# Ternary weight scale: sum of absolute weights rebuilt as a tree of reductions, a transpose and a small matmul

A Trainium2 kernel in raw Bass, reviewed for correctness before it was run.

## The reference

~~~python
import numpy as np
import jax
import jax.numpy as jnp
def _softmax(x, axis=-1):
    return jax.nn.softmax(x, axis=axis)
def _gelu(x):
    return jax.nn.gelu(x, approximate=True)
def _silu(x):
    return jax.nn.silu(x)
def _sigmoid(x):
    return jax.nn.sigmoid(x)
def _layernorm(x, axis=-1, eps=1e-05):
    m = jnp.mean(x, axis=axis, keepdims=True)
    v = jnp.var(x, axis=axis, keepdims=True)
    return (x - m) / jnp.sqrt(v + eps)
def _scatter_add(tgt, idx, src, axis=0):
    return tgt.at[idx].add(src)
def _segment_sum(src, seg, n):
    return jax.ops.segment_sum(src, seg, n)
kernel_name = 'mk_seq_preln_d1_jaxref_r4_71c0b6'
def setup_inputs(seed: int=0):
    np.random.seed(seed)
    _w = jnp.asarray
    def _L0_attn_setup():
        import jax, jax.numpy as jnp
        import numpy as np
        D_MODEL = 256
        N_HEADS = 16
        N_KV_HEADS = 4
        HEAD_DIM = 64
        S = 4
        W = 64
        B = 2
        T = 512
        def _sink_mask(seq_len, sink, window):
            t = jnp.arange(seq_len)
            i = t[:, None]
            j = t[None, :]
            sink_band = j < min(sink, seq_len)
            window_band = j >= jnp.maximum(i - window + 1, 0)
            causal = j <= i
            return causal & (sink_band | window_band)
        key = jax.random.key(seed)
        ks = jax.random.split(key, 5)
        scale = 0.02
        X = jax.random.normal(ks[0], (B, T, D_MODEL), dtype=jnp.float32)
        Wq = jax.random.normal(ks[1], (D_MODEL, N_HEADS * HEAD_DIM), dtype=jnp.float32) * scale
        Wk = jax.random.normal(ks[2], (D_MODEL, N_KV_HEADS * HEAD_DIM), dtype=jnp.float32) * scale
        Wv = jax.random.normal(ks[3], (D_MODEL, N_KV_HEADS * HEAD_DIM), dtype=jnp.float32) * scale
        Wo = jax.random.normal(ks[4], (N_HEADS * HEAD_DIM, D_MODEL), dtype=jnp.float32) * scale
        return {'X': X, 'Wq': Wq, 'Wk': Wk, 'Wv': Wv, 'Wo': Wo}
    _L0_attn_in = _L0_attn_setup()
    def _L0_ffn_setup():
        import jax, jax.numpy as jnp
        import numpy as np
        LN_EPS = 1e-05
        def layer_norm(x, g, b):
            mu = jnp.mean(x, axis=-1, keepdims=True)
            var = jnp.mean(jnp.square(x - mu), axis=-1, keepdims=True)
            return (x - mu) * jax.lax.rsqrt(var + LN_EPS) * g + b
        def ternary_quant(w):
            scale = 1.0 / jnp.clip(jnp.mean(jnp.abs(w)), 1e-05)
            wq = jnp.clip(jnp.round(w * scale), -1.0, 1.0) / scale
            return w + jax.lax.stop_gradient(wq - w)
        key = jax.random.key(seed)
        ks = jax.random.split(key, 3)
        dim, hidden = (256, 1024)
        B, S = (8, 256)
        x = jax.random.normal(ks[0], (B, S, dim), dtype=jnp.float32)
        w1 = jax.random.normal(ks[1], (hidden, dim), dtype=jnp.float32) * 0.02
        w2 = jax.random.normal(ks[2], (dim, hidden), dtype=jnp.float32) * 0.02
        return {'x': x, 'ln1_g': jnp.ones((dim,), jnp.float32), 'ln1_b': jnp.zeros((dim,), jnp.float32), 'w1': w1, 'b1': jnp.zeros((hidden,), jnp.float32), 'ln2_g': jnp.ones((hidden,), jnp.float32), 'ln2_b': jnp.zeros((hidden,), jnp.float32), 'w2': w2, 'b2': jnp.zeros((dim,), jnp.float32)}
    _L0_ffn_in = _L0_ffn_setup()
    _d = {'L0_attn_X': _L0_attn_in['X'], 'L0_attn_Wq': _L0_attn_in['Wq'], 'L0_attn_Wk': _L0_attn_in['Wk'], 'L0_attn_Wv': _L0_attn_in['Wv'], 'L0_attn_Wo': _L0_attn_in['Wo'], 'L0_ffn_ln1_g': _L0_ffn_in['ln1_g'], 'L0_ffn_ln1_b': _L0_ffn_in['ln1_b'], 'L0_ffn_w1': _L0_ffn_in['w1'], 'L0_ffn_b1': _L0_ffn_in['b1'], 'L0_ffn_ln2_g': _L0_ffn_in['ln2_g'], 'L0_ffn_ln2_b': _L0_ffn_in['ln2_b'], 'L0_ffn_w2': _L0_ffn_in['w2'], 'L0_ffn_b2': _L0_ffn_in['b2']}
    _x0 = _d['L0_attn_X']
    _d['L0_attn_X'] = jax.random.normal(jax.random.fold_in(jax.random.key(seed), 1), (8, 512, 256), dtype=_x0.dtype)
    del _x0
    return _d
def reference(L0_attn_X, L0_attn_Wq, L0_attn_Wk, L0_attn_Wv, L0_attn_Wo, L0_ffn_ln1_g, L0_ffn_ln1_b, L0_ffn_w1, L0_ffn_b1, L0_ffn_ln2_g, L0_ffn_ln2_b, L0_ffn_w2, L0_ffn_b2):
    def _L0_attn_ref(X, Wq, Wk, Wv, Wo):
        import jax, jax.numpy as jnp
        import numpy as np
        D_MODEL = 256
        N_HEADS = 16
        N_KV_HEADS = 4
        HEAD_DIM = 64
        S = 4
        W = 64
        B = 2
        T = 512
        def _sink_mask(seq_len, sink, window):
            t = jnp.arange(seq_len)
            i = t[:, None]
            j = t[None, :]
            sink_band = j < min(sink, seq_len)
            window_band = j >= jnp.maximum(i - window + 1, 0)
            causal = j <= i
            return causal & (sink_band | window_band)
        b, t, _ = X.shape
        d = HEAD_DIM
        Q = (X @ Wq).reshape(b, t, N_HEADS, d)
        K = (X @ Wk).reshape(b, t, N_KV_HEADS, d)
        V = (X @ Wv).reshape(b, t, N_KV_HEADS, d)
        rep = N_HEADS // N_KV_HEADS
        K = jnp.repeat(K, rep, axis=2)
        V = jnp.repeat(V, rep, axis=2)
        scale = 1.0 / np.sqrt(d)
        logits = jnp.einsum('bthd,bshd->bhts', Q * scale, K)
        M = _sink_mask(t, S, W)[None, None]
        neg = jnp.finfo(logits.dtype).min
        masked = jnp.where(M, logits, neg)
        mx = jnp.max(masked, axis=-1, keepdims=True)
        exp = jnp.exp(masked - mx) * M.astype(logits.dtype)
        denom = jnp.maximum(jnp.sum(exp, axis=-1, keepdims=True), jnp.finfo(logits.dtype).tiny)
        P = exp / denom
        Y = jnp.einsum('bhts,bshd->bthd', P, V)
        return Y.reshape(b, t, N_HEADS * d) @ Wo
    def _L0_ffn_ref(x, ln1_g, ln1_b, w1, b1, ln2_g, ln2_b, w2, b2):
        import jax, jax.numpy as jnp
        import numpy as np
        LN_EPS = 1e-05
        def layer_norm(x, g, b):
            mu = jnp.mean(x, axis=-1, keepdims=True)
            var = jnp.mean(jnp.square(x - mu), axis=-1, keepdims=True)
            return (x - mu) * jax.lax.rsqrt(var + LN_EPS) * g + b
        def ternary_quant(w):
            scale = 1.0 / jnp.clip(jnp.mean(jnp.abs(w)), 1e-05)
            wq = jnp.clip(jnp.round(w * scale), -1.0, 1.0) / scale
            return w + jax.lax.stop_gradient(wq - w)
        h = layer_norm(x, ln1_g, ln1_b)
        h = jnp.einsum('bsd,hd->bsh', h, ternary_quant(w1)) + b1
        h = jax.nn.gelu(h, approximate=False)
        h = layer_norm(h, ln2_g, ln2_b)
        out = jnp.einsum('bsh,dh->bsd', h, ternary_quant(w2)) + b2
        return out
    x = L0_attn_X
    x = x + _L0_attn_ref(_layernorm(x, axis=-1), L0_attn_Wq, L0_attn_Wk, L0_attn_Wv, L0_attn_Wo)
    x = x + _L0_ffn_ref(_layernorm(x, axis=-1), L0_ffn_ln1_g, L0_ffn_ln1_b, L0_ffn_w1, L0_ffn_b1, L0_ffn_ln2_g, L0_ffn_ln2_b, L0_ffn_w2, L0_ffn_b2)
    return x
_drawn_inputs = setup_inputs
def setup_inputs(seed=0):
    import zlib
    import numpy as np
    out = dict(_drawn_inputs(seed))
    spreads = {'L0_ffn_ln1_g': (1.0, 0.2),
     'L0_ffn_ln1_b': (0.0, 0.1),
     'L0_ffn_b1': (0.0, 0.1),
     'L0_ffn_ln2_g': (1.0, 0.2),
     'L0_ffn_ln2_b': (0.0, 0.1),
     'L0_ffn_b2': (0.0, 0.1)}
    factors = {'L0_attn_Wq': 8.0, 'L0_attn_Wk': 8.0}
    for name, (base, spread) in spreads.items():
        noise = np.random.default_rng([zlib.crc32(name.encode()), seed]).standard_normal(out[name].shape)
        drawn = base * np.exp(spread * noise) if base else spread * noise
        out[name] = jnp.asarray(drawn.astype(out[name].dtype))
    for name, factor in factors.items():
        out[name] = (out[name] * factor).astype(out[name].dtype)
    return out
~~~

## The kernel before

This version passed the check below.

Parts that the change does not touch are left out, as marked.

~~~python
from contextlib import ExitStack
import concourse.bass as bass
from concourse import mybir
P = 128
F32 = mybir.dt.float32
F32R = mybir.dt.float32r
BF16 = mybir.dt.bfloat16
ALU = mybir.AluOpType
ACT = mybir.ActivationFunctionType
WINDOW = 64
SINK = 4
HD = 64
LN_EPS = 1e-5
MASKED = -1.0e30
TINY = 1.1754943508222875e-38
BIG = 3.0e38
def layer_kernel(nc, X, Wq, Wk, Wv, Wo, ln1_g, ln1_b, w1, b1, ln2_g, ln2_b, w2, b2, out):
    B, T, D = X.shape
    NH = Wq.shape[1] // HD
    NKV = Wk.shape[1] // HD
    REP = NH // NKV
    HID = w1.shape[0]
    NQ = T // P
    KD = D // P
    KF = HID // P
    KO = NH * HD // P
    KM = NKV * HD // P
    HALO = WINDOW + SINK
    KEYS = P + HALO
    EXT = NQ * KEYS
    HALF = EXT // 2
    UNITS = NQ * NKV
    SCALE = 1.0 / HD ** 0.5
# ... lines 34 to 37 left out
    with ctx:
        def sb(name, shape, dt=F32, scope=ctx):
            return scope.enter_context(nc.sbuf_tensor(name, shape, dt))
        def sem(name):
            return ctx.enter_context(nc.semaphore(name))
# ... lines 43 to 47 left out
        t1T = sb("t1T", [P, KD, HID], F32R)
        t2T = sb("t2T", [P, KF, D], F32R)
        bias1 = sb("bias1", [P, HID])
        bias2 = sb("bias2", [P, D])
        g1 = sb("g1", [P, KD])
        g2 = sb("g2", [P, KF])
        lnb1 = sb("lnb1", [P, KD])
        lnb2 = sb("lnb2", [P, KF])
        mask_first = sb("mask_first", [P, P])
        mask_rest = sb("mask_rest", [P, KEYS])
        ident = sb("ident", [P, P])
        ident_bf = sb("ident_bf", [P, P], BF16)
        ones = sb("ones", [P, P])
        neg_half = sb("neg_half", [P, NQ])
        wscale = sb("wscale", [P, 2])
        winv = sb("winv", [P, 2])
        gate = sb("gate", [P, 32])
        wsum = sb("wsum", [P, 2])
        wmean = sb("wmean", [P, 2])
        setup = ExitStack()
        with setup:
            st_wq = sb("st_wq", [P, KD, NH * HD], scope=setup)
            st_wk = sb("st_wk", [P, KD, NKV * HD], scope=setup)
            st_wv = sb("st_wv", [P, KD, NKV * HD], scope=setup)
            st_wo = sb("st_wo", [P, KO, D], scope=setup)
            st_w1 = sb("st_w1", [P, KF, D], scope=setup)
            st_w2 = sb("st_w2", [P, KD, HID], scope=setup)
            pos = sb("pos", [P, KF * D], BF16, scope=setup)
            neg = sb("neg", [P, KF * D], BF16, scope=setup)
            tern = sb("tern", [P, 2, KF * D], BF16, scope=setup)
        attn = ExitStack()
        with attn:
            stats = sb("stats", [P, NQ, 6], scope=attn)
            moments = sb("moments", [P, NQ, 2], scope=attn)
            var_eps = sb("var_eps", [P, NQ], scope=attn)
            rstd = sb("rstd", [P, NQ], scope=attn)
            xt_hi, xt_lo = (sb(f"xt_{s}", [P, KD, NQ, KEYS], F32R, attn) for s in ("hi", "lo"))
            q_hi, q_lo = (sb(f"q_{s}", [P, KO, T], F32R, attn) for s in ("hi", "lo"))
            k_hi, k_lo = (sb(f"k_{s}", [P, KM, EXT], F32R, attn) for s in ("hi", "lo"))
            ks_hi, ks_lo = (sb(f"ks_{s}", [P, KM, EXT], F32R, attn) for s in ("hi", "lo"))
            v_own = sb("v_own", [P, NQ, NKV, 2, HD], scope=attn)
            v_halo = sb("v_halo", [HALO, NQ - 1, NKV, 2, HD], scope=attn)
            scores = sb("scores", [P, 2, REP, KEYS], scope=attn)
            xn = scores[:, :, :, :].rearrange("p a j k -> p (a j k)")[:, 0:NQ * D]\
                .rearrange("p (n d) -> p n d", n=NQ)
            probs = sb("probs", [P, 2, REP, KEYS], scope=attn)
            neg_max = sb("neg_max", [P, 2, REP], scope=attn)
            row_sum = sb("row_sum", [P, 2, REP], scope=attn)
            row_rec = sb("row_rec", [P, 2, REP], scope=attn)
# ... lines 97 to 100 left out
        with ffn:
# ... lines 102 to 114 left out
            h_moments = sb("h_moments", [P, NQ, 2], scope=ffn)
            h_var = sb("h_var", [P, NQ], scope=ffn)
            h_rstd = sb("h_rstd", [P, NQ], scope=ffn)
            ht_hi, ht_lo = (sb(f"ht_{s}", [P, KF, T], F32R, ffn) for s in ("hi", "lo"))
        psum = ExitStack()
        with psum:
            ps_score = [psum.enter_context(nc.psum_tensor(f"ps_score{i}", [P, 512], F32)) for i in range(2)]
            ps_job = [psum.enter_context(nc.psum_tensor(f"ps_job{i}", [P, 512], F32)) for i in range(2)]
            ps_pt_own = psum.enter_context(nc.psum_tensor("ps_pt_own", [P, 512], F32))
            ps_pt_halo = psum.enter_context(nc.psum_tensor("ps_pt_halo", [P, 512], F32))
            ps_y = [psum.enter_context(nc.psum_tensor(f"ps_y{i}", [P, 512], F32)) for i in range(2)]
        psum_ffn = ExitStack()
        with psum_ffn:
            ps_z = [psum_ffn.enter_context(nc.psum_tensor(f"ps_z{i}", [P, 1024], F32)) for i in range(2)]
            ps_t = [psum_ffn.enter_context(nc.psum_tensor(f"ps_t{i}", [P, 512], F32)) for i in range(2)]
            ps_o = [psum_ffn.enter_context(nc.psum_tensor(f"ps_o{i}", [P, 512], F32)) for i in range(2)]
        x_loaded = sem("x_loaded")
        w_loaded = [sem(f"w_loaded{i}") for i in range(4)]
        pool_consts = sem("pool_consts")
        masks_ready = sem("masks_ready")
        hi_ready = sem("hi_ready")
        sums_ready = sem("sums_ready")
        total_ready = sem("total_ready")
        dve_step = sem("dve_step")
        tern_ready = sem("tern_ready")
        tern_T = sem("tern_T")
        tT_ready = sem("tT_ready")
        bias_mm = sem("bias_mm")
        setup_done = sem("setup_done")
        dve_chain = sem("dve_chain")
        var_ready = sem("var_ready")
        rstd_ready = sem("rstd_ready")
        xn_ready = sem("xn_ready")
        job_mm = sem("job_mm")
        job_hi = sem("job_hi")
        job_free = sem("job_free")
        ext_ready = sem("ext_ready")
        k_swapped = sem("k_swapped")
        score_mm = sem("score_mm")
        score_free = sem("score_free")
        exp_done = sem("exp_done")
        rec_chain = sem("rec_chain")
        rec_ready = sem("rec_ready")
# ... lines 158 to 179 left out
        JOBS = KD + 2 * KM + NQ + KO + NQ
        J_K, J_V = KD, KD + 2 * KM
        J_Q = J_V + NQ
        J_O = J_Q + KO
        assert JOBS % 2 == 0
        T_JOBS = KD + KF
        assert T_JOBS % 2 == 0
        PAIRS = 2 * UNITS
        HALOS = UNITS - NKV
        block = ctx.enter_context(nc.Block())
        @block.sync
        def _(sp):
            sp.dma_start(st_w1[:, :, :], w1.rearrange("(n p) d -> p n d", p=P)).then_inc(w_loaded[1], 16)
            sp.dma_start(st_w2[:, :, :], w2.rearrange("(n p) h -> p n h", p=P)).then_inc(w_loaded[2], 16)
            with nc.allow_non_contiguous_dma(reason="per-partition vectors of the layer norms"):
                sp.dma_start(g1[:, :], ln1_g.rearrange("(k p) -> p k", p=P)).then_inc(w_loaded[3], 16)
# ... lines 196 to 214 left out
        def _(pool):
            def pool_gate():
                pool.tensor_tensor(gate[:, 0:1], ones[:, 0:1], ones[:, 0:1], ALU.mult)
            n = [0]
            def link(ins):
                n[0] += 1
                ins.then_inc(pool_consts, 1)
                pool.wait_ge(pool_consts, n[0])
            pool.memset(ones[:, :], 1.0)
            pool.memset(neg_half[:, :], -0.5)
            for m in (ident, ident_bf):
                link(pool.memset(m[:, :], 0.0))
                link(pool.affine_select(out=m[:, :], in_=m[:, :], compare_op=ALU.not_equal, fill=1.0,
                                        base=0, pattern=[[-1, P]], channel_multiplier=1))
            for m in (mask_first, mask_rest):
                link(pool.memset(m[:, :], 0.0))
                link(pool.affine_select(out=m[:, 0:P], in_=m[:, 0:P], compare_op=ALU.is_ge, fill=MASKED,
                                        base=0, pattern=[[-1, P]], channel_multiplier=1))
                lo = SINK if m is mask_first else 0
                link(pool.affine_select(out=m[:, lo:P], in_=m[:, lo:P], compare_op=ALU.is_ge, fill=MASKED,
                                        base=lo + WINDOW - 1, pattern=[[1, P - lo]], channel_multiplier=-1))
            link(pool.affine_select(out=mask_rest[:, P:P + WINDOW], in_=mask_rest[:, P:P + WINDOW],
                                    compare_op=ALU.is_ge, fill=MASKED, base=-1, pattern=[[1, WINDOW]],
                                    channel_multiplier=-1))
            pool.memset(wsum[:, :], 0.0).then_inc(masks_ready, 1)
            pool.wait_ge(setup_done, 1)
            for xt in (xt_hi, xt_lo):
                for k in range(KD):
                    pool.memset(xt[:, k, 0, P:KEYS].bitcast(F32), 0.0)
            with pool.Fori(0, B) as b:
                pool.wait_ge(var_ready, b + 1)
                pool.tensor_tensor(rstd[:, :], var_eps[:, :], neg_half[:, :], ALU.pow).then_inc(rstd_ready, 1)
                pool.wait_ge(job_free, b * JOBS + (2 + KD))
                pool_gate()
                for k in range(KD):
                    for xt in (xt_hi, xt_lo):
                        pool.tensor_copy(xt[:, k, 1:NQ, P:P + WINDOW], xt[:, k, 0:NQ - 1, WINDOW:P])
                        last = pool.tensor_copy(xt[:, k, 1:NQ, P + WINDOW:KEYS],
                                                xt[:, k, 0:1, 0:SINK].to_broadcast([P, NQ - 1, SINK]))
                last.then_inc(ext_ready, 1)
                for u in range(UNITS):
                    w = P if u < NKV else KEYS
                    pool.wait_ge(rec_ready, b * UNITS + (2 + u + 1))
                    pool.tensor_tensor(probs[:, u % 2, :, 0:w], probs[:, u % 2, :, 0:w],
                                       row_rec[:, u % 2, :].unsqueeze(2).to_broadcast([P, REP, w]), ALU.mult)\
                        .then_inc(probs_ready, 1)
            with pool.Fori(0, B) as c:
                pool.wait_ge(f_pow_in, c * (2 + NQ) + 1)
                pool.tensor_tensor(f_r1[:, :], f_var[:, :], neg_half[:, :], ALU.pow).then_inc(f_pow_out, 1)
                pool.wait_ge(f_pow_in, c * (2 + NQ) + 2)
                pool.tensor_tensor(f_r2[:, :], f_var2[:, :], neg_half[:, :], ALU.pow).then_inc(f_pow_out, 1)
                pool.wait_ge(o_free, c * NQ + 2)
                pool.tensor_tensor(f_xb[:, :, :], x_all[:, bass.ds(c * NQ, NQ), :],
                                   bias2[:, :].unsqueeze(1).to_broadcast([P, NQ, D]), ALU.add)\
                    .then_inc(f_pool, 1)
                for t in range(NQ):
                    pool.wait_ge(f_pow_in, c * (2 + NQ) + (3 + t))
                    pool.tensor_tensor(h_rstd[:, t:t + 1], h_var[:, t:t + 1], neg_half[:, 0:1], ALU.pow)\
                        .then_inc(f_pow_out, 1)
                    pool.wait_ge(f_pow_out, c * (2 + NQ) + (3 + t))
                    pool_gate()
                    pool.tensor_scalar(hid[:, t, :], hid[:, t, :], h_moments[:, t, 0:1], h_rstd[:, t:t + 1],
                                       ALU.subtract, ALU.mult).then_inc(hn_ready, 1)
        @block.scalar
        def _(act):
            for dst, src in ((st_wq, Wq), (st_wk, Wk), (st_wv, Wv), (st_wo, Wo)):
                act.dma_start(dst[:, :, :], src.rearrange("(k p) n -> p k n", p=P)).then_inc(w_loaded[0], 16)
            act.wait_ge(masks_ready, 1)
            act.wait_ge(w_loaded[1], 16)
            act.activation(pos[:, :], st_w1[:, :, :].rearrange("p n d -> p (n d)"), ACT.Abs,
                           accum_out=wsum[:, 0:1]).then_inc(sums_ready, 1)
            act.wait_ge(w_loaded[2], 16)
            act.activation(neg[:, :], st_w2[:, :, :].rearrange("p n d -> p (n d)"), ACT.Abs,
                           accum_out=wsum[:, 1:2]).then_inc(sums_ready, 1)
            act.wait_ge(w_loaded[0], 64)
            for hi, src in ((wq_hi, st_wq), (wk_hi, st_wk), (wv_hi, st_wv), (wo_hi, st_wo)):
                act.activation(hi[:, :, :], src[:, :, :], ACT.Copy).then_inc(hi_ready, 1)
            act.wait_ge(setup_done, 1)
            def hi_part(b, job, dst, src, scale=1.0):
                act.wait_ge(job_mm, b * JOBS + (job + 1))
                act.activation(dst, src, ACT.Copy, scale=scale).then_inc(job_hi, 1)
            def exps(b, u):
                w = P if u < NKV else KEYS
                act.wait_ge(score_free, b * PAIRS + (2 + 2 * u + 2))
                act.wait_ge(rec_ready, b * UNITS + (u + 1))
                act.wait_ge(pt_mm, b * UNITS + (u + 1))
                for j in range(REP):
                    last = act.activation(probs[:, u % 2, j, 0:w], scores[:, u % 2, j, 0:w], ACT.Exp,
                                          bias=neg_max[:, u % 2, j:j + 1], scale=-1.0,
                                          accum_out=row_sum[:, u % 2, j:j + 1])
                last.then_inc(exp_done, 1)
            def copy_pt(b, u):
                act.wait_ge(pt_mm, b * UNITS + (2 + u + 1))
                act.wait_ge(y_mm, b * UNITS + (u + 1))
                act.activation(pt_own[:, u % 2, :], ps_pt_own[:, :], ACT.Copy).then_inc(pt_own_done, 1)
            def y_hi_part(b, u):
                qb, g = divmod(u, NKV)
                act.wait_ge(y_mm, b * UNITS + (2 + u + 1))
                if g == 0:
                    act.wait_ge(job_mm, b * JOBS + (J_O + qb))
                for half in range(2):
                    rows = slice(half * HD, (half + 1) * HD)
                    src = ps_y[u % 2][rows, :].rearrange("p (m h q) -> p m h q", m=2, h=2)[:, :, half, :]
                    last = act.activation(y_hi[rows, 2 * g:2 * g + 2, :], src, ACT.Copy)
                last.then_inc(y_hi_done, 1)
            with act.Fori(0, B) as b:
                for k in range(KD):
                    hi_part(b, k, xt_hi[:, k, :, 0:P], ps_job[k % 2][:, :].rearrange("p (n t) -> p n t", n=NQ))
                for i in range(2 * KM):
                    m, h = divmod(i, 2)
                    hi_part(b, J_K + i, k_hi[:, m, h * HALF:(h + 1) * HALF], ps_job[(J_K + i) % 2][:, 0:HALF])
                for m in range(KO):
                    hi_part(b, J_Q + m, q_hi[:, m, :], ps_job[(J_Q + m) % 2][:, :], scale=SCALE)
                for s in range(UNITS + 3):
                    if s < UNITS:
# ... lines 330 to 332 left out
                    if 0 <= s - 3 < UNITS:
                        y_hi_part(b, s - 3)
            act.wait_ge(job_free, 2 + B * JOBS)
            with act.Fori(0, B) as c:
                def t_hi_part(job, dst, gain):
                    act.wait_ge(t_mm, c * T_JOBS + (job + 1))
                    act.activation(dst, ps_t[job % 2][:, :], ACT.Copy, scale=gain).then_inc(t_hi, 1)
                for k in range(KD):
                    t_hi_part(k, fx_hi[:, k, :], g1[:, k:k + 1])
                for t in range(NQ):
                    act.wait_ge(z_free, c * NQ + (2 + t + 1))
                    act.activation(hid[:, t, :], hid[:, t, :], ACT.Gelu).then_inc(gelu_done, 1)
                for k in range(KF):
                    t_hi_part(KD + k, ht_hi[:, k, :], g2[:, k:k + 1])
        @block.vector
        def _(dve):
            def dve_gate(i=0):
                dve.memset(gate[:, 1 + i:2 + i], 0.0)
            for i, (s, n) in enumerate(((job_free, 2), (score_free, 2), (exp_done, 2), (rec_ready, 2), (probs_ready, 2),
                         (pt_mm, 2), (pt_own_done, 1), (pt_halo_done, 1), (y_mm, 2), (y_free, 2),
                         (t_free, 2), (z_free, 2), (o_free, 2), (x_loaded, 16), (stored, 16))):
                dve.memset(gate[:, 8 + i:9 + i], 0.0).then_inc(s, n)
            steps = [0]
            def link(ins):
                steps[0] += 1
                ins.then_inc(dve_step, 1)
                dve.wait_ge(dve_step, steps[0])
            dve.wait_ge(total_ready, 1)
            link(dve.tensor_scalar(wmean[:, :], ps_job[0][:, 0:2], 1.0 / (HID * D), 1e-5, ALU.mult, ALU.max))
            link(dve.reciprocal(wscale[:, :], wmean[:, :]))
            link(dve.reciprocal(winv[:, :], wscale[:, :]))
            for i, st in enumerate((st_w1, st_w2)):
                flat = st[:, :, :].rearrange("p n d -> p (n d)")
                link(dve.tensor_scalar(pos[:, :], flat, wscale[:, i:i + 1], 0.5, ALU.mult, ALU.is_gt))
                link(dve.tensor_scalar(neg[:, :], flat, wscale[:, i:i + 1], -0.5, ALU.mult, ALU.is_lt))
                dve.tensor_tensor(tern[:, i, :], pos[:, :], neg[:, :], ALU.subtract).then_inc(tern_ready, 1)
                dve.wait_ge(tern_ready, i + 1)
            for i, (lo, hi, src) in enumerate(((wq_lo, wq_hi, st_wq), (wk_lo, wk_hi, st_wk),
                                               (wv_lo, wv_hi, st_wv), (wo_lo, wo_hi, st_wo))):
                dve.wait_ge(hi_ready, i + 1)
                last = dve.tensor_tensor(lo[:, :, :], src[:, :, :], hi[:, :, :].bitcast(F32), ALU.subtract)
            for i, dst in enumerate((t1T[:, 0, :], t1T[:, 1, :],
                                     t2T[:, 0:KF // 2, :].rearrange("p k d -> p (k d)"),
                                     t2T[:, KF // 2:KF, :].rearrange("p k d -> p (k d)"))):
                dve.wait_ge(tern_T, i + 1)
                dve.tensor_copy(dst, (ps_score + ps_y)[i][:, :].bitcast(BF16)).then_inc(tT_ready, 1)
            dve.wait_ge(w_loaded[3], 96)
            dve.wait_ge(bias_mm, 1)
            for h in range(2):
                dve.scalar_tensor_tensor(out=bias1[:, 512 * h:512 * h + 512], in0=(ps_pt_own, ps_pt_halo)[h][:, :],
                                         scalar=winv[:, 0:1], in1=bias1[:, 512 * h:512 * h + 512],
                                         op0=ALU.mult, op1=ALU.add)
            dve.scalar_tensor_tensor(out=bias2[:, :], in0=ps_job[1][:, 0:D], scalar=winv[:, 1:2],
                                     in1=bias2[:, :], op0=ALU.mult, op1=ALU.add).then_inc(setup_done, 1)
            def lo_part(b, job, hi_index, dst, hi, src, scale=None):
                dve.wait_ge(job_hi, b * (KD + 2 * KM + KO) + (hi_index + 1))
                if scale is None:
                    ins = dve.tensor_tensor(dst, src, hi.bitcast(F32), ALU.subtract)
                else:
                    ins = dve.scalar_tensor_tensor(out=dst, in0=src, scalar=scale, in1=hi.bitcast(F32),
                                                   op0=ALU.mult, op1=ALU.subtract)
                ins.then_inc(job_free, 1)
            def mask_and_max(b, u):
# ... lines 396 to 398 left out
                for pair in range(2):
                    dve.wait_ge(score_mm, b * PAIRS + (2 * u + pair + 1))
                    dve_gate(1 + (2 * u + pair) % 4)
                    for j in (pair, pair + 2):
                        last = dve.tensor_tensor_reduce(
                            scores[:, u % 2, j, 0:w], ps_score[pair][:, (j // 2) * 256:(j // 2) * 256 + w],
                            mask[:, 0:w], -1.0, BIG, ALU.add, ALU.min, neg_max[:, u % 2, j:j + 1])
                    last.then_inc(score_free, 1)
            def reciprocals(b, u):
                dve.wait_ge(exp_done, b * UNITS + (2 + u + 1))
                dve.wait_ge(probs_ready, b * UNITS + (u + 1))
                dve.tensor_scalar(row_rec[:, u % 2, :], row_sum[:, u % 2, :], TINY, None, ALU.max)\
                    .then_inc(rec_chain, 1)
                dve.wait_ge(rec_chain, b * UNITS + (u + 1))
# ... lines 413 to 426 left out
            def add_residual(b, qb):
                dve.wait_ge(job_mm, b * JOBS + (J_O + qb + 1))
                row = x_all[:, bass.ds(b * NQ + qb, 1), :].rearrange("p o d -> p (o d)")
                dve.tensor_tensor(row, row, ps_job[(J_O + qb) % 2][:, 0:D], ALU.add).then_inc(job_free, 1)
            CHAIN = 2
            with dve.Fori(0, B) as b:
# ... lines 433 to 442 left out
                dve.wait_ge(dve_chain, b * CHAIN + 2)
                dve.tensor_scalar(var_eps[:, :], moments[:, :, 1], LN_EPS, None, ALU.add).then_inc(var_ready, 1)
                dve.wait_ge(rstd_ready, b + 1)
                for n in range(NQ):
                    row = x_all[:, bass.ds(b * NQ + n, 1), :].rearrange("p o d -> p (o d)")
                    last = dve.tensor_scalar(xn[:, n, :], row, moments[:, n, 0:1], rstd[:, n:n + 1],
                                             ALU.subtract, ALU.mult)
                last.then_inc(xn_ready, 1)
                for k in range(KD):
                    lo_part(b, k, k, xt_lo[:, k, :, 0:P], xt_hi[:, k, :, 0:P],
                            ps_job[k % 2][:, :].rearrange("p (n t) -> p n t", n=NQ))
                for i in range(2 * KM):
                    m, h = divmod(i, 2)
                    cols = slice(h * HALF, (h + 1) * HALF)
                    lo_part(b, J_K + i, KD + i, k_lo[:, m, cols], k_hi[:, m, cols],
                            ps_job[(J_K + i) % 2][:, 0:HALF])
                for n in range(NQ):
                    dve.wait_ge(job_mm, b * JOBS + (J_V + n + 1))
                    bank = ps_job[(J_V + n) % 2]
                    own = bank[:, 0:NKV * HD].rearrange("p (g o d) -> p g o d", g=NKV, o=1)
                    ins = dve.tensor_copy(v_own[:, n, :, :, :], own.to_broadcast([P, NKV, 2, HD]))
# ... lines 464 to 467 left out
                for m in range(KO):
                    lo_part(b, J_Q + m, KD + 2 * KM + m, q_lo[:, m, :], q_hi[:, m, :],
                            ps_job[(J_Q + m) % 2][:, :], scale=SCALE)
                for s in range(UNITS + 4):
                    if s < UNITS:
# ... lines 473 to 482 left out
            F_CHAIN = 5 + 2 * NQ
            with dve.Fori(0, B) as c:
# ... lines 485 to 496 left out
                step(last)
                dve.tensor_scalar(f_var[:, :], f_moments[:, :, 1], LN_EPS, None, ALU.add).then_inc(f_pow_in, 1)
                dve.wait_ge(f_pow_out, c * (2 + NQ) + 1)
                step(dve.tensor_tensor(f_var2[:, :], f_moments[:, :, 1], f_r1[:, :], ALU.mult))
                step(dve.tensor_tensor(f_var2[:, :], f_var2[:, :], f_r1[:, :], ALU.mult))
                dve.tensor_scalar(f_var2[:, :], f_var2[:, :], LN_EPS, None, ALU.add).then_inc(f_pow_in, 1)
                dve.wait_ge(f_pow_out, c * (2 + NQ) + 2)
                step(dve.tensor_tensor(f_rstd[:, :], f_r1[:, :], f_r2[:, :], ALU.mult))
                for n in range(NQ):
                    row = x_all[:, bass.ds(c * NQ + n, 1), :].rearrange("p o d -> p (o d)")
                    last = dve.tensor_scalar(f_xn[:, n, :], row, f_moments[:, n, 0:1], f_rstd[:, n:n + 1],
                                             ALU.subtract, ALU.mult)
                last.then_inc(f_xn_ready, 1)
                def t_lo_part(job, dst, hi, gain):
                    dve.wait_ge(t_hi, c * T_JOBS + (job + 1))
                    dve.scalar_tensor_tensor(out=dst, in0=ps_t[job % 2][:, :], scalar=gain, in1=hi.bitcast(F32),
                                             op0=ALU.mult, op1=ALU.subtract).then_inc(t_free, 1)
                for k in range(KD):
                    t_lo_part(k, fx_lo[:, k, :], fx_hi[:, k, :], g1[:, k:k + 1])
                def hidden(t):
                    dve.wait_ge(z_mm, c * NQ + (t + 1))
                    dve.scalar_tensor_tensor(out=hid[:, t, :], in0=ps_z[t % 2][:, :], scalar=winv[:, 0:1],
                                             in1=bias1[:, :], op0=ALU.mult, op1=ALU.add).then_inc(z_free, 1)
                def hidden_stats(t):
                    dve.wait_ge(gelu_done, c * NQ + (t + 1))
                    dve.bn_stats(h_stats[:, t, 0, :], hid[:, t, 0:512])
                    step(dve.bn_stats(h_stats[:, t, 1, :], hid[:, t, 512:1024]))
                    step(dve.bn_aggr(h_moments[:, t, :], h_stats[:, t, :, :].rearrange("p a s -> p (a s)")))
                    dve.tensor_scalar(h_var[:, t:t + 1], h_moments[:, t, 1:2], LN_EPS, None, ALU.add)\
                        .then_inc(f_pow_in, 1)
                for t in range(NQ + 1):
                    if t < NQ:
                        hidden(t)
                    if t >= 1:
                        hidden_stats(t - 1)
                for k in range(KF):
                    t_lo_part(KD + k, ht_lo[:, k, :], ht_hi[:, k, :], g2[:, k:k + 1])
                dve.wait_ge(stored, c * 16 + 16)
                dve.wait_ge(f_pool, c + 1)
                for t in range(NQ):
                    dve.wait_ge(o_mm, c * NQ + (t + 1))
                    dve.scalar_tensor_tensor(out=f_out[:, t, :], in0=ps_o[t % 2][:, 0:D], scalar=winv[:, 1:2],
                                             in1=f_xb[:, t, :], op0=ALU.mult, op1=ALU.add).then_inc(o_free, 1)
                assert links[0] == F_CHAIN
        @block.tensor
        def _(pe):
            pe.wait_ge(masks_ready, 1)
            pe.wait_ge(sums_ready, 2)
            pe.matmul(ps_job[0][:, 0:2], ones[:, :], wsum[:, :], start=True, stop=True).then_inc(total_ready, 1)
            for i in range(4):
                bank = (ps_score + ps_y)[i][:, :].bitcast(BF16)
                pe.wait_ge(tern_ready, i // 2 + 1)
                for n in range(KF):
                    if i < 2:
                        src = tern[:, 0, n * D + i * P:n * D + (i + 1) * P]
                    else:
                        k, d = (i - 2) * (KF // 2) + n // 2, n % 2
                        src = tern[:, 1, d * HID + k * P:d * HID + (k + 1) * P]
                    last = pe.transpose(bank[:, n * P:(n + 1) * P], src, ident_bf[:, :])
                last.then_inc(tern_T, 1)
            pe.wait_ge(tT_ready, 4)
            pe.wait_ge(w_loaded[3], 96)
            for h in range(2):
                for k in range(KD):
                    pe.matmul((ps_pt_own, ps_pt_halo)[h][:, :], lnb1[:, k:k + 1].to_broadcast([P, P]),
                              t1T[:, k, 512 * h:512 * h + 512].bitcast(F32), start=(k == 0), stop=(k == KD - 1))
            for k in range(KF):
                last = pe.matmul(ps_job[1][:, 0:D], lnb2[:, k:k + 1].to_broadcast([P, P]),
                                 t2T[:, k, :].bitcast(F32), start=(k == 0), stop=(k == KF - 1))
            last.then_inc(bias_mm, 1)
            pe.wait_ge(setup_done, 1)
# ... lines 568 to 588 left out
            def transpose_probs(b, u):
# ... lines 590 to 593 left out
                for j in range(REP):
                    last = pe.transpose(ps_pt_own[:, j * P:(j + 1) * P], probs[:, u % 2, j, 0:P], ident[:, :])
                if u >= NKV:
                    for j in range(REP):
                        last = pe.transpose(ps_pt_halo[0:HALO, j * P:(j + 1) * P], probs[:, u % 2, j, P:KEYS],
                                            ident[:, :])
                last.then_inc(pt_mm, 1)
            def outputs_of(b, u):
# ... lines 602 to 606 left out
                v = v_own[:, qb, g, :, :].rearrange("p t d -> p (t d)")
                last = pe.matmul(ps_y[u % 2][:, :], v, pt_own[:, u % 2, :], start=True, stop=(qb == 0))
                if qb:
                    v = v_halo[:, qb - 1, g, :, :].rearrange("p t d -> p (t d)")
                    last = pe.matmul(ps_y[u % 2][:, :], v, pt_halo[:, u % 2, :], start=False, stop=True)
                last.then_inc(y_mm, 1)
            def output_product(b, qb):
                pe.wait_ge(y_free, b * UNITS + (2 + (qb + 1) * NKV))
                pe.wait_ge(job_free, b * JOBS + (J_O + qb + 1))
                split_matmul(ps_job[(J_O + qb) % 2][:, 0:D],
                             [(y_hi[:, k, :], y_lo[:, k, :], wo_hi[:, k, :], wo_lo[:, k, :]) for k in range(KO)])\
                    .then_inc(job_mm, 1)
            with pe.Fori(0, B) as b:
                pe.wait_ge(xn_ready, b + 1)
                for k in range(KD):
                    pe.wait_ge(job_free, b * JOBS + (k + 1))
                    for n in range(NQ):
                        last = pe.transpose(ps_job[k % 2][:, n * P:(n + 1) * P], xn[:, n, k * P:(k + 1) * P],
                                            ident[:, :])
                    last.then_inc(job_mm, 1)
                pe.wait_ge(ext_ready, b + 1)
                for i in range(2 * KM):
                    m, h = divmod(i, 2)
                    pe.wait_ge(job_free, b * JOBS + (J_K + i + 1))
                    cols = slice(h * (NQ // 2), (h + 1) * (NQ // 2))
                    split_matmul(ps_job[(J_K + i) % 2][:, 0:HALF],
                                 [(wk_hi[:, k, m * P:(m + 1) * P], wk_lo[:, k, m * P:(m + 1) * P],
                                   xt_hi[:, k, cols, :], xt_lo[:, k, cols, :]) for k in range(KD)])\
                        .then_inc(job_mm, 1)
                for n in range(NQ):
                    pe.wait_ge(job_free, b * JOBS + (J_V + n + 1))
                    bank = ps_job[(J_V + n) % 2]
                    last = split_matmul(bank[:, 0:256],
                                        [(xt_hi[:, k, n, 0:P], xt_lo[:, k, n, 0:P], wv_hi[:, k, :], wv_lo[:, k, :])
# ... lines 641 to 646 left out
                for m in range(KO):
                    pe.wait_ge(job_free, b * JOBS + (J_Q + m + 1))
                    split_matmul(ps_job[(J_Q + m) % 2][:, :],
                                 [(wq_hi[:, k, m * P:(m + 1) * P], wq_lo[:, k, m * P:(m + 1) * P],
                                   xt_hi[:, k, :, 0:P], xt_lo[:, k, :, 0:P]) for k in range(KD)])\
# ... lines 652 to 671 left out
            with pe.Fori(0, B) as c:
                pe.wait_ge(f_xn_ready, c + 1)
                for k in range(KD):
                    pe.wait_ge(t_free, c * T_JOBS + (k + 1))
                    for n in range(NQ):
                        last = pe.transpose(ps_t[k % 2][:, n * P:(n + 1) * P], f_xn[:, n, k * P:(k + 1) * P],
                                            ident[:, :])
                    last.then_inc(t_mm, 1)
                pe.wait_ge(t_free, c * T_JOBS + (2 + KD))
# ... lines 681 to 687 left out
                pe.wait_ge(hn_ready, c * NQ + NQ)
                for k in range(KF):
                    pe.wait_ge(t_free, c * T_JOBS + (KD + k + 1))
                    for n in range(NQ):
                        last = pe.transpose(ps_t[(KD + k) % 2][:, n * P:(n + 1) * P],
                                            hid[:, n, k * P:(k + 1) * P], ident[:, :])
                    last.then_inc(t_mm, 1)
                pe.wait_ge(t_free, c * T_JOBS + (2 + T_JOBS))
                for t in range(NQ):
                    pe.wait_ge(o_free, c * NQ + (t + 1))
                    ternary_matmul(ps_o[t % 2][:, 0:D],
                                   [(ht_hi[:, k, t * P:(t + 1) * P], ht_lo[:, k, t * P:(t + 1) * P], t2T[:, k, :])
                                    for k in range(KF)]).then_inc(o_mm, 1)
_INS = ['L0_attn_X', 'L0_attn_Wq', 'L0_attn_Wk', 'L0_attn_Wv', 'L0_attn_Wo', 'L0_ffn_ln1_g', 'L0_ffn_ln1_b',
        'L0_ffn_w1', 'L0_ffn_b1', 'L0_ffn_ln2_g', 'L0_ffn_ln2_b', 'L0_ffn_w2', 'L0_ffn_b2']
_OUTS = [((8, 512, 256), 'float32')]
def kernel(**inputs):
    import numpy as _np
    import concourse.bacc as _bacc
    from concourse import mybir as _mybir
    from concourse.bass_utils import run_bass_kernel_spmd as _run
    nc = _bacc.Bacc("TRN2", target_bir_lowering=False, num_devices=1)
    arrays, args = {}, []
    for name in _INS:
        a = _np.ascontiguousarray(inputs[name])
        arrays[f"in_{name}_dram"] = a
        args.append(nc.dram_tensor(f"in_{name}_dram", a.shape, _mybir.dt.from_np(a.dtype), kind="ExternalInput").ap())
    for i, (shape, dtype) in enumerate(_OUTS):
        dt = _mybir.dt.from_np(_np.dtype(dtype))
        args.append(nc.dram_tensor(f"out_{i}_dram", shape, dt, kind="ExternalOutput").ap())
# ... lines 718 to 721 left out
~~~

## The change

The ternary quantiser needs the mean of |w| for each of the two FFN weight matrices, and its rounding threshold follows that mean. The change replaces one long running accumulation per partition with a tree of short fp32 sums. ScalarE writes |w| to `abs_w`, and VectorE folds 2048 values per partition to 64, then 8, then 1. TensorE transposes the 128 partial sums of each matrix into one row, VectorE folds 128 to 8 to 1, and a matmul of ones against a 2×2 diagonal broadcasts both totals to all partitions.

~~~diff
--- before.py
+++ after.py
@@ -6,8 +6,9 @@
 F32R = mybir.dt.float32r
 BF16 = mybir.dt.bfloat16
 ALU = mybir.AluOpType
 ACT = mybir.ActivationFunctionType
+AX_X = mybir.AxisListType.X
 WINDOW = 64
 SINK = 4
 HD = 64
 LN_EPS = 1e-5
@@ -71,8 +72,14 @@
             st_wv = sb("st_wv", [P, KD, NKV * HD], scope=setup)
             st_wo = sb("st_wo", [P, KO, D], scope=setup)
             st_w1 = sb("st_w1", [P, KF, D], scope=setup)
             st_w2 = sb("st_w2", [P, KD, HID], scope=setup)
+            abs_w = sb("abs_w", [P, 2, KF * D], scope=setup)
+            abs_64 = sb("abs_64", [P, 2, 64], scope=setup)
+            abs_8 = sb("abs_8", [P, 2, 8], scope=setup)
+            tot_row = sb("tot_row", [2, 8], scope=setup)
+            tot = sb("tot", [2, 1], scope=setup)
+            tot_diag = sb("tot_diag", [2, 2], scope=setup)
             pos = sb("pos", [P, KF * D], BF16, scope=setup)
             neg = sb("neg", [P, KF * D], BF16, scope=setup)
             tern = sb("tern", [P, 2, KF * D], BF16, scope=setup)
         attn = ExitStack()
@@ -132,8 +139,9 @@
         w_loaded = [sem(f"w_loaded{i}") for i in range(4)]
         pool_consts = sem("pool_consts")
         masks_ready = sem("masks_ready")
         hi_ready = sem("hi_ready")
+        abs_ready = sem("abs_ready")
         sums_ready = sem("sums_ready")
         total_ready = sem("total_ready")
         dve_step = sem("dve_step")
         tern_ready = sem("tern_ready")
@@ -235,9 +243,9 @@
                                         base=lo + WINDOW - 1, pattern=[[1, P - lo]], channel_multiplier=-1))
             link(pool.affine_select(out=mask_rest[:, P:P + WINDOW], in_=mask_rest[:, P:P + WINDOW],
                                     compare_op=ALU.is_ge, fill=MASKED, base=-1, pattern=[[1, WINDOW]],
                                     channel_multiplier=-1))
-            pool.memset(wsum[:, :], 0.0).then_inc(masks_ready, 1)
+            pool.memset(gate[:, 31:32], 0.0).then_inc(masks_ready, 1)
             pool.wait_ge(setup_done, 1)
             for xt in (xt_hi, xt_lo):
                 for k in range(KD):
                     pool.memset(xt[:, k, 0, P:KEYS].bitcast(F32), 0.0)
@@ -278,15 +286,12 @@
         @block.scalar
         def _(act):
             for dst, src in ((st_wq, Wq), (st_wk, Wk), (st_wv, Wv), (st_wo, Wo)):
                 act.dma_start(dst[:, :, :], src.rearrange("(k p) n -> p k n", p=P)).then_inc(w_loaded[0], 16)
-            act.wait_ge(masks_ready, 1)
             act.wait_ge(w_loaded[1], 16)
-            act.activation(pos[:, :], st_w1[:, :, :].rearrange("p n d -> p (n d)"), ACT.Abs,
-                           accum_out=wsum[:, 0:1]).then_inc(sums_ready, 1)
+            act.activation(abs_w[:, 0, :], st_w1[:, :, :].rearrange("p n d -> p (n d)"), ACT.Abs).then_inc(abs_ready, 1)
             act.wait_ge(w_loaded[2], 16)
-            act.activation(neg[:, :], st_w2[:, :, :].rearrange("p n d -> p (n d)"), ACT.Abs,
-                           accum_out=wsum[:, 1:2]).then_inc(sums_ready, 1)
+            act.activation(abs_w[:, 1, :], st_w2[:, :, :].rearrange("p n d -> p (n d)"), ACT.Abs).then_inc(abs_ready, 1)
             act.wait_ge(w_loaded[0], 64)
             for hi, src in ((wq_hi, st_wq), (wk_hi, st_wk), (wv_hi, st_wv), (wo_hi, st_wo)):
                 act.activation(hi[:, :, :], src[:, :, :], ACT.Copy).then_inc(hi_ready, 1)
             act.wait_ge(setup_done, 1)
@@ -356,9 +361,18 @@
             def link(ins):
                 steps[0] += 1
                 ins.then_inc(dve_step, 1)
                 dve.wait_ge(dve_step, steps[0])
+            dve.wait_ge(masks_ready, 1)
+            dve.wait_ge(abs_ready, 2)
+            link(dve.tensor_reduce(abs_64[:, :, :], abs_w[:, :, :].rearrange("p w (a c) -> p w a c", a=64), AX_X, ALU.add))
+            link(dve.tensor_reduce(abs_8[:, :, :], abs_64[:, :, :].rearrange("p w (a c) -> p w a c", a=8), AX_X, ALU.add))
+            dve.tensor_reduce(wsum[:, :], abs_8[:, :, :], AX_X, ALU.add).then_inc(sums_ready, 1)
             dve.wait_ge(total_ready, 1)
+            link(dve.tensor_reduce(tot_row[:, :], ps_job[0][0:2, 0:P].rearrange("w (a c) -> w a c", a=8), AX_X, ALU.add))
+            link(dve.tensor_reduce(tot[:, :], tot_row[:, :], AX_X, ALU.add))
+            dve.tensor_scalar(tot_diag[:, :], ident[0:2, 0:2], tot[:, 0:1], None, ALU.mult).then_inc(sums_ready, 1)
+            dve.wait_ge(total_ready, 2)
             link(dve.tensor_scalar(wmean[:, :], ps_job[0][:, 0:2], 1.0 / (HID * D), 1e-5, ALU.mult, ALU.max))
             link(dve.reciprocal(wscale[:, :], wmean[:, :]))
             link(dve.reciprocal(winv[:, :], wscale[:, :]))
             for i, st in enumerate((st_w1, st_w2)):
@@ -540,10 +554,12 @@
                 assert links[0] == F_CHAIN
         @block.tensor
         def _(pe):
             pe.wait_ge(masks_ready, 1)
+            pe.wait_ge(sums_ready, 1)
+            pe.transpose(ps_job[0][0:2, 0:P], wsum[:, :], ident[:, :]).then_inc(total_ready, 1)
             pe.wait_ge(sums_ready, 2)
-            pe.matmul(ps_job[0][:, 0:2], ones[:, :], wsum[:, :], start=True, stop=True).then_inc(total_ready, 1)
+            pe.matmul(ps_job[0][:, 0:2], ones[0:2, :], tot_diag[:, :], start=True, stop=True).then_inc(total_ready, 1)
             for i in range(4):
                 bank = (ps_score + ps_y)[i][:, :].bitcast(BF16)
                 pe.wait_ge(tern_ready, i // 2 + 1)
                 for n in range(KF):
~~~

## The check

The check is the build for the chip, then a run in the instruction-level simulator with its race detector on. The run must end, and the outputs must be finite and agree with the reference within bounds. The ways it can end:

A. it passes
B. a data race: two accesses to the same memory (SBUF, PSUM or DRAM) that nothing orders, a PSUM bank conflict among them
C. a semaphore race: a wait that different increments can meet, or an increment or clear that is not ordered with a wait and can change what the wait sees
D. deadlock or hang: instructions wait on each other for ever, whether the build finds the cycle, the simulator stops, or the run times out
E. NaN or inf turns up in an output or on the way
F. wrong values: finite, but they differ from the reference by more than the check allows
G. a read of memory that was never written or still holds another tile's data, or an access out of bounds
H. the build refuses the kernel: no space, an operand or instruction that the hardware rules do not allow, or a check of the builder such as low-precision accumulation
I. the chip stops the program with an error

## The review, before the run

The main risk is the new handshake between VectorE and TensorE, because `sums_ready` and `total_ready` are now both used twice.

**Handshake counts.**
- The DVE stream is: wait `abs_ready` 2, reduce to `wsum` (`sums_ready` = 1), wait `total_ready` 1, build `tot_diag` (`sums_ready` = 2), wait `total_ready` 2.
- The PE stream is: wait `sums_ready` 1, transpose (`total_ready` = 1), wait `sums_ready` 2, matmul (`total_ready` = 2).
- Each semaphore has one incrementing engine and the steps alternate, so there is no cycle and no ambiguous wait.
- ACT gives exactly two `abs_ready` increments. It no longer touches `sums_ready`.
- `masks_ready` still gets one increment, now on the memset of `gate[:, 31:32]`. The visible gate columns are 0, about 1 to 5, and 8 to 22, so column 31 looks free.

**PSUM bank `ps_job[0]`.**
- The transpose writes `[0:2, 0:P]`, and DVE reads it after `total_ready` 1.
- The matmul overwrites `[:, 0:2]` only after `sums_ready` 2. The reduction that read the bank was already waited for by `link`.
- DVE reads `wmean` from the bank after `total_ready` 2. PE and DVE never hold the bank together.
- The final matmul has `start=True` and writes all 128 partitions of both columns, so nothing unwritten is read.

**Same-engine hazards on DVE.**
- `abs_64`, `abs_8`, `tot_row` and `tot` are each followed by `link` or by a round trip through PE before their next use.
- `tot` is a pointer scalar, and its producer is linked.
- The extra `link` calls only shift `steps[0]`, which is counted in the same order.

**Loads and constants.**
- DVE reads `st_w1` and `st_w2` after `abs_ready` 2. ACT reached that only after `w_loaded[1]` and `w_loaded[2]`.
- `ident` is covered by `dve.wait_ge(masks_ready, 1)`.
- ACT can drop its `masks_ready` wait because it no longer accumulates into the memset `wsum`. `wsum` is now fully overwritten by a reduction.

**Space and aliasing.**
- The setup scope grows from 52 KiB to about 68.6 KiB per partition. The attention scope that reuses the bytes is above 100 KiB, so the peak is unchanged.
- `pos`, `neg` and `tern` move to roughly 53.9–70.3 KB of the scope, under `k_lo`, `ks_hi` and `ks_lo`. `abs_w` lies under `q_lo`, `k_hi` and `k_lo`.
- ACT, Pool and PE wait for `setup_done`, and DVE itself raises it after `tern_T` and `bias_mm`. Any copy that fills `ks` must follow the K jobs, which come after that. `xn`, at about 84 KB, lies beyond the setup region.

**Shapes.**
- 2048 = 64·32, 64 = 8·8 and 128 = 8·16. Every reduction is over the innermost axis, with matching outputs.
- The transpose of `[128, 2]` against the full `ident` has the form already used for `ps_pt_halo[0:HALO, …]`.
- `ones[0:2, :]` as stationary with `tot_diag` as moving has K = 2. It gives out[m, n] = Σₖ diag[k, n] = tot[n], so each column holds its own matrix's total.
- All operands start at partition 0.

**Numerics.**
- Everything is fp32, and multiplying by 1.0 and adding 0 do not disturb the total.
- The tree has a smaller rounding error than a 2048-long running sum, so the thresholds at ±0.5 move by ulps at most. One flipped weight among 262144 would change outputs only slightly.

**Least trusted place.** The positional `AX_X, ALU.add` of `tensor_reduce` deserves the least trust, with its outputs that sometimes drop the reduced axis (`[P, 2, 64]`) and sometimes keep it (`[2, 1]`). No shown line of the earlier kernel uses this instruction. The form is the ordinary one, and element counts agree in each call.

Chances: A 89%, B 2%, C 1%, D 1%, E 1%, F 2%, G 1%, H 3%, I 0%.

Forecast: A

## The result

The version passed the check.

## Which parts matter

Each of these was run through the same check:

- the change without its part at lines 239 to 239 (from `pool.memset(wsum[:, :], 0.0).then_inc(masks_ready, 1)`) of the kernel before: passed the check
- the change without its part at lines 282 to 288 (from `act.wait_ge(masks_ready, 1)`) of the kernel before: read memory that it had not written, or went out of bounds ("RuntimeError: Attempt to read data for sbuf tensor tot_diag (id: 45) accessed memory that's uninitialized")
- the change without its part at lines 360 to 545 (from `dve.wait_ge(total_ready, 1)`) of the kernel before: deadlocked ("DeadlockException: Deadlock detected! / simulate(): machine quiescent with 53 timeline(s) still parked — deadlock: /   core 0 I-1594: parked on DeviceAcquire { device: Engine { engine: PE, component: WAIT_STAGE }, role: OTHER, parts: DeviceParts { mask: 65535, mode: 0 } }")

## Why

The riskiest place is the two-round exchange between VectorE and TensorE, since `sums_ready` and `total_ready` are each raised twice.

**The exchange.**
- VectorE waits `dve.wait_ge(abs_ready, 2)`, folds to `wsum` and raises `sums_ready` to 1. It then waits for `total_ready` 1.
- TensorE passes `pe.wait_ge(sums_ready, 1)` and transposes `wsum`, raising `total_ready` to 1.
- VectorE folds the row, writes `tot_diag` and raises `sums_ready` to 2.
- TensorE passes `pe.wait_ge(sums_ready, 2)`. The matmul raises `total_ready` to 2, which VectorE awaits before `wmean`.

Each semaphore has one raising engine and the rounds alternate, so no wait can be met by the wrong increment.

**Runs with a part left out.**
- With ScalarE's old part kept, ScalarE raises `sums_ready` twice itself and nothing raises `abs_ready`. VectorE stays at `dve.wait_ge(abs_ready, 2)`, in front of every write of `tot_diag`. TensorE's two waits are met by ScalarE, so the matmul reads `tot_diag` unwritten. The tool names exactly that tensor. This shows that the meaning of `sums_ready` 2 rests on VectorE alone raising it.
- The part at lines 360 to 545 holds VectorE's and TensorE's changes together. Without it, `dve.wait_ge(total_ready, 1)` stands in front of all of VectorE's ternary work. `pe.wait_ge(sums_ready, 2)` stands in front of the matmul that raises `total_ready`. ScalarE now raises `abs_ready` instead, so no instruction raises `sums_ready`. TensorE waits for it for ever, and VectorE waits for TensorE. The tool reports a parked PE instruction but names no semaphore; that step comes from the code.
- With `pool.memset(wsum[:, :], 0.0)` kept, the check still passes. The memset only writes a value that the `tensor_reduce` into `wsum` overwrites, and `dve.wait_ge(masks_ready, 1)` orders the two writes. Moving the increment to `gate[:, 31:32]` is therefore tidying.

**Bank `ps_job[0]`.** The transpose, the row reduction, the broadcast matmul and the `wmean` read take turns through the same four values. The reduction is also behind a `link`. Leaving VectorE's second wait at 1 would let `wmean` read a bank that the matmul is writing, where partitions 2 to 127 of columns 0 and 1 were not written before that matmul (not run).

**Chained VectorE reads.** `abs_64`, `abs_8`, `tot_row` and `tot` each have a `link` before the next read. A missing `link` would leave a read after write on one engine unordered (not run).

**Reused memory.** By size, `abs_w` lies under the later `q_lo`, `k_hi` and `k_lo`. ScalarE's attention writes stand behind `act.wait_ge(setup_done, 1)`. VectorE's own reads of the new setup buffers were each waited for, by a `link` or by a round trip through TensorE, and it has already waited `total_ready` 2 for TensorE's read of `tot_diag`.

**Values.** 2048 = 64·32, 64 = 8·8 and 128 = 8·16. With K = 2, out[m, n] equals `tot[n]`, so column 0 serves `w1` and column 1 serves `w2`. A `tot` used without the diagonal would mix the matrices or lose a column (not run).

**Not settled.** The kernel before passed too, so no run shows that the tree gains accuracy that the check can see. No run removes a single wait or a single `link`. How close any weight lies to the ±0.5 threshold is not shown.

## On a chip

The simulator pass does not show how the chip rounds the fp32 transpose and the fp32 broadcast matmul, and a last-bit change in the scale can move a weight that lies at a rounding threshold; nothing shown measures this. The Trainium skill's page "VectorE: DVE Perf Modes" reports stale same-engine reads on trn2 without a semaphore, and the `link` waits in the code cover the new chain.

## The review in hindsight

The forecast was right. The step that decided it was writing out both instruction streams and noting that "Each semaphore has one incrementing engine and the steps alternate". The two failing runs both break at that exchange: one through ScalarE raising `sums_ready` in VectorE's place, the other through nobody raising it.

The remark that `wsum` "is now fully overwritten by a reduction" fits the run that kept the old memset and passed. The address arithmetic for the reused setup memory also holds against the declared sizes that are printed. Those give about 95 KiB for the attention scope, with lines 97 to 100 left out, so "above 100 KiB" cannot be recounted here, but 95 KiB already exceeds the 68.6 KiB of the setup scope.

Two numeric statements went further than the evidence. "Everything is fp32, and multiplying by 1.0 and adding 0 do not disturb the total" takes an exact fp32 pass through TensorE for granted. "One flipped weight among 262144 would change outputs only slightly" was not worked out. The pass shows only that the result stays within the bounds.

The doubt about the `tensor_reduce` call form was reasonable to name, and the build accepted it.

## What to carry to other kernels

When a one-shot handshake becomes two rounds on the same semaphores, list every engine that raises each one and check that a given value can have only one meaning. The run that kept the old ScalarE increments met both TensorE waits and let the matmul read an unwritten tile. When a semaphore's increments move to another engine, check the old raiser, the new raiser and every waiter together: here, leaving out the VectorE and TensorE side ended in a deadlock. Before dropping a memset whose buffer becomes fully overwritten, check that no read comes ahead of the overwriting instruction; if other engines still wait on the memset's increment, move it to another instruction that completes after the work it announces.
